# First-tile placement of the third query rotation, and a two-part layer-norm deviation (tiles 0 to 6, then tile 7) at the start of the feed-forward phase

A Trainium2 kernel in raw Bass, reviewed for correctness before it was run.

## The reference

~~~python
import numpy as np
import jax
import jax.numpy as jnp
def _softmax(x, axis=-1):
    return jax.nn.softmax(x, axis=axis)
def _gelu(x):
    return jax.nn.gelu(x, approximate=True)
def _silu(x):
    return jax.nn.silu(x)
def _sigmoid(x):
    return jax.nn.sigmoid(x)
def _layernorm(x, axis=-1, eps=1e-05):
    m = jnp.mean(x, axis=axis, keepdims=True)
    v = jnp.var(x, axis=axis, keepdims=True)
    return (x - m) / jnp.sqrt(v + eps)
def _scatter_add(tgt, idx, src, axis=0):
    return tgt.at[idx].add(src)
def _segment_sum(src, seg, n):
    return jax.ops.segment_sum(src, seg, n)
kernel_name = 'mk_seq_postln_d1_jaxref_r8_ed8a14'
def setup_inputs(seed: int=0):
    np.random.seed(seed)
    _w = jnp.asarray
    def _L0_attn_setup():
        import jax, jax.numpy as jnp
        import numpy as np
        H = 32
        KV = 8
        D = 128
        WINDOW = 128
        THETA = 10000.0
        def _rope_tables(seq_len, dtype=jnp.float32):
            inv_freq = 1.0 / THETA ** (jnp.arange(0, D, 2, dtype=jnp.float32) / D)
            t = jnp.arange(seq_len, dtype=jnp.float32)
            freqs = t[:, None] * inv_freq[None, :]
            emb = jnp.concatenate([freqs, freqs], axis=-1)
            return (jnp.cos(emb).astype(dtype), jnp.sin(emb).astype(dtype))
        def _rotate_half(x):
            x1, x2 = (x[..., :D // 2], x[..., D // 2:])
            return jnp.concatenate([-x2, x1], axis=-1)
        key = jax.random.key(seed)
        ks = jax.random.split(key, 5)
        B, S, E = (1, 256, 512)
        sc = 0.02
        return {'hidden_states': jax.random.normal(ks[0], (B, S, E), jnp.float32), 'Wq': jax.random.normal(ks[1], (H * D, E), jnp.float32) * sc, 'Wk': jax.random.normal(ks[2], (KV * D, E), jnp.float32) * sc, 'Wv': jax.random.normal(ks[3], (KV * D, E), jnp.float32) * sc, 'Wo': jax.random.normal(ks[4], (E, H * D), jnp.float32) * sc}
    _L0_attn_in = _L0_attn_setup()
    def _L0_ffn_setup():
        import jax, jax.numpy as jnp
        import numpy as np
        def sparsemax(z):
            E = z.shape[-1]
            z_sorted = -jnp.sort(-z, axis=-1)
            z_cum = jnp.cumsum(z_sorted, axis=-1)
            k = jnp.arange(1, E + 1, dtype=z.dtype)
            support = 1.0 + k * z_sorted > z_cum
            k_z = jnp.sum(support, axis=-1, keepdims=True)
            tau_sum = jnp.take_along_axis(z_cum, k_z.astype(jnp.int32) - 1, axis=-1)
            tau = (tau_sum - 1.0) / k_z.astype(z.dtype)
            return jnp.maximum(z - tau, 0.0)
        key = jax.random.key(seed)
        ks = jax.random.split(key, 6)
        B, S, D_IN, D_OUT, E, R = (8, 256, 512, 512, 8, 16)
        x = jax.random.normal(ks[0], (B, S, D_IN), dtype=jnp.float32)
        W_base = jax.random.normal(ks[1], (D_OUT, D_IN), dtype=jnp.float32) * D_IN ** (-0.5)
        b_base = jax.random.normal(ks[2], (D_OUT,), dtype=jnp.float32) * 0.01
        W_router = jax.random.normal(ks[3], (E, D_IN), dtype=jnp.float32) * D_IN ** (-0.5)
        b_router = jnp.zeros((E,), dtype=jnp.float32)
        lora_A = jax.random.normal(ks[4], (E, D_IN, R), dtype=jnp.float32) * D_IN ** (-0.5)
        lora_B = jnp.zeros((E, R, D_OUT), dtype=jnp.float32)
        return {'x': x, 'W_base': W_base, 'b_base': b_base, 'W_router': W_router, 'b_router': b_router, 'lora_A': lora_A, 'lora_B': lora_B}
    _L0_ffn_in = _L0_ffn_setup()
    _d = {'L0_attn_hidden_states': _L0_attn_in['hidden_states'], 'L0_attn_Wq': _L0_attn_in['Wq'], 'L0_attn_Wk': _L0_attn_in['Wk'], 'L0_attn_Wv': _L0_attn_in['Wv'], 'L0_attn_Wo': _L0_attn_in['Wo'], 'L0_ffn_W_base': _L0_ffn_in['W_base'], 'L0_ffn_b_base': _L0_ffn_in['b_base'], 'L0_ffn_W_router': _L0_ffn_in['W_router'], 'L0_ffn_b_router': _L0_ffn_in['b_router'], 'L0_ffn_lora_A': _L0_ffn_in['lora_A'], 'L0_ffn_lora_B': _L0_ffn_in['lora_B']}
    _x0 = _d['L0_attn_hidden_states']
    _d['L0_attn_hidden_states'] = jax.random.normal(jax.random.fold_in(jax.random.key(seed), 1), (2, 1024, 512), dtype=_x0.dtype)
    del _x0
    return _d
def reference(L0_attn_hidden_states, L0_attn_Wq, L0_attn_Wk, L0_attn_Wv, L0_attn_Wo, L0_ffn_W_base, L0_ffn_b_base, L0_ffn_W_router, L0_ffn_b_router, L0_ffn_lora_A, L0_ffn_lora_B):
    def _L0_attn_ref(hidden_states, Wq, Wk, Wv, Wo):
        import jax, jax.numpy as jnp
        import numpy as np
        H = 32
        KV = 8
        D = 128
        WINDOW = 128
        THETA = 10000.0
        def _rope_tables(seq_len, dtype=jnp.float32):
            inv_freq = 1.0 / THETA ** (jnp.arange(0, D, 2, dtype=jnp.float32) / D)
            t = jnp.arange(seq_len, dtype=jnp.float32)
            freqs = t[:, None] * inv_freq[None, :]
            emb = jnp.concatenate([freqs, freqs], axis=-1)
            return (jnp.cos(emb).astype(dtype), jnp.sin(emb).astype(dtype))
        def _rotate_half(x):
            x1, x2 = (x[..., :D // 2], x[..., D // 2:])
            return jnp.concatenate([-x2, x1], axis=-1)
        B, S, E = hidden_states.shape
        q = (hidden_states @ Wq.T).reshape(B, S, H, D).transpose(0, 2, 1, 3)
        k = (hidden_states @ Wk.T).reshape(B, S, KV, D).transpose(0, 2, 1, 3)
        v = (hidden_states @ Wv.T).reshape(B, S, KV, D).transpose(0, 2, 1, 3)
        cos, sin = _rope_tables(S, hidden_states.dtype)
        cos = cos[None, None]
        sin = sin[None, None]
        q = q * cos + _rotate_half(q) * sin
        k = k * cos + _rotate_half(k) * sin
        k = jnp.repeat(k, H // KV, axis=1)
        v = jnp.repeat(v, H // KV, axis=1)
        scores = jnp.einsum('bhqd,bhkd->bhqk', q, k) / jnp.sqrt(jnp.asarray(D, q.dtype))
        i = jnp.arange(S)[:, None]
        j = jnp.arange(S)[None, :]
        band = jnp.abs(i - j) < WINDOW
        scores = jnp.where(band[None, None], -jnp.inf, scores)
        attn = jax.nn.softmax(scores, axis=-1)
        out = jnp.einsum('bhqk,bhkd->bhqd', attn, v)
        out = out.transpose(0, 2, 1, 3).reshape(B, S, H * D)
        return out @ Wo.T
    def _L0_ffn_ref(x, W_base, b_base, W_router, b_router, lora_A, lora_B):
        import jax, jax.numpy as jnp
        import numpy as np
        def sparsemax(z):
            E = z.shape[-1]
            z_sorted = -jnp.sort(-z, axis=-1)
            z_cum = jnp.cumsum(z_sorted, axis=-1)
            k = jnp.arange(1, E + 1, dtype=z.dtype)
            support = 1.0 + k * z_sorted > z_cum
            k_z = jnp.sum(support, axis=-1, keepdims=True)
            tau_sum = jnp.take_along_axis(z_cum, k_z.astype(jnp.int32) - 1, axis=-1)
            tau = (tau_sum - 1.0) / k_z.astype(z.dtype)
            return jnp.maximum(z - tau, 0.0)
        base_out = jnp.einsum('bsd,od->bso', x, W_base) + b_base
        logits = jnp.einsum('bsd,ed->bse', x, W_router) + b_router
        weights = sparsemax(logits)
        h = jnp.einsum('bsd,edr->bser', x, lora_A)
        expert_out = jnp.einsum('bser,bse,ero->bso', h, weights, lora_B)
        return base_out + expert_out
    x = L0_attn_hidden_states
    x = _layernorm(x + _L0_attn_ref(x, L0_attn_Wq, L0_attn_Wk, L0_attn_Wv, L0_attn_Wo), axis=-1)
    x = _layernorm(x + _L0_ffn_ref(x, L0_ffn_W_base, L0_ffn_b_base, L0_ffn_W_router, L0_ffn_b_router, L0_ffn_lora_A, L0_ffn_lora_B), axis=-1)
    return x
_drawn_inputs = setup_inputs
def setup_inputs(seed=0):
    import zlib
    import numpy as np
    out = dict(_drawn_inputs(seed))
    spreads = {'L0_ffn_b_router': (0.0, 0.524), 'L0_ffn_lora_B': (0.0, 0.1)}
    factors = {'L0_attn_Wq': 8.0,
     'L0_attn_Wk': 8.0,
     'L0_attn_Wv': 2.724,
     'L0_attn_Wo': 2.689,
     'L0_ffn_b_base': 8.0}
    for name, (base, spread) in spreads.items():
        noise = np.random.default_rng([zlib.crc32(name.encode()), seed]).standard_normal(out[name].shape)
        drawn = base * np.exp(spread * noise) if base else spread * noise
        out[name] = jnp.asarray(drawn.astype(out[name].dtype))
    for name, factor in factors.items():
        out[name] = (out[name] * factor).astype(out[name].dtype)
    return out
~~~

## The kernel before

This version passed the check below.

Parts that the change does not touch are left out, as marked.

~~~python
from contextlib import ExitStack
import concourse.bass as bass
from concourse import mybir
from concourse.alu_op_type import AluOpType as ALU
ACT = mybir.ActivationFunctionType
AX = mybir.AxisListType
F32 = mybir.dt.float32
F32R = mybir.dt.float32r
BF16 = mybir.dt.bfloat16
P = 128
HEADS_PER_KV = 4
EPS = 1e-5
MASKED = -3.0e38
def score_chunks(i, tiles):
    first_bank = 3 if i in (2, 4) else 4
    start = (4 - first_bank) * P
    cuts = {0: [4, 3], 1: [4, 3], 2: [3, 2, 2], 3: [4, 3], 4: [3, 4], 5: [2, 2, 3], 6: [2, 2, 3], 7: [4, 3]}[i]
    chunks, t = [], 0
    for n in cuts:
        block = (i + 1 + t) % tiles
        assert block + n <= tiles + 1
        chunks.append((start + t * P, block, n))
# ... lines 23 to 25 left out
def attention_ffn(nc, xT, x, wqT, wkvT, woT, loraB, b_base, b_router, cosT, sinT, ranks, out):
    B, S, E = x.shape
    KV = woT.shape[0]
    H = HEADS_PER_KV
    D = wkvT.shape[2] // 2
    C = E // P
    T = S // P
    TV = T - 1
    KEYS = TV * P
    R = loraB.shape[0]
    NEXP = b_router.shape[0]
    RANK = R // NEXP
    HP = H * P
    SCALE = float(D) ** -0.5
    assert D == P and R == P and T == 8 and C == 4 and H == 4 and E == 512
    ctx = ExitStack()
    with ctx:
        def sb(name, shape, dt=F32):
            return ctx.enter_context(nc.sbuf_tensor(name, shape, dt))
        def sem(name):
            return ctx.enter_context(nc.semaphore(name))
# ... lines 47 to 82 left out
        row_inv = sb("row_inv", [P, 2, H])
        h_sb = sb("h_sb", [P, T, R + NEXP])
        bb = sb("bb", [P, E])
        small = sb("small", [P, 3 * T + 2 * NEXP + 4])
        stats = sb("stats", [P, T, 6])
        mv = sb("mv", [P, T, 2])
        std = sb("std", [P, T])
        rstd = sb("rstd", [P, T])
        mv2 = sb("mv2", [P, T, 2])
        std2 = sb("std2", [P, T])
        rstd2 = sb("rstd2", [P, T])
        z = sb("z", [P, T, NEXP])
        zs = sb("zs", [P, T, NEXP])
        zc = sb("zc", [P, T, NEXP])
        zk = sb("zk", [P, T, NEXP])
        zt = sb("zt", [P, T, NEXP])
        wts = sb("wts", [P, T, NEXP])
        kz, tau, rk = (small[:, i * T:(i + 1) * T] for i in range(3))
        br = small[:, 3 * T:3 * T + NEXP]
        rank = small[:, 3 * T + NEXP:3 * T + 2 * NEXP]
        eps = small[:, 3 * T + 2 * NEXP:3 * T + 2 * NEXP + 1]
        ps_s = ctx.enter_context(nc.psum_tensor("ps_s", [P, 2, 1024], F32))
        ps_t = ctx.enter_context(nc.psum_tensor("ps_t", [P, 2, 512], F32))
        ps_o = ctx.enter_context(nc.psum_tensor("ps_o", [P, 512], F32))
        ps_m = ctx.enter_context(nc.psum_tensor("ps_m", [P, 512], F32))
# ... lines 108 to 110 left out
        assert C * S + 6 * 4 * P <= 2 * H * KEYS
        first_rope = [(k_next[:, 0:512], rope_s[:]), (k_next[:, 512:1024], rope_a[:])] \
            + [(first_q[2 * i], first_q[2 * i + 1]) for i in range(3)]
        consts_in = sem("consts_in")
# ... lines 115 to 149 left out
        f_mean2 = sem("f_mean2")
        f_stat, f_std, f_rstd, f_norm = sem("f_stat"), sem("f_std"), sem("f_rstd"), sem("f_norm")
        f_turned, f_hi, f_lo, f_h, f_copied = (sem("f_turned"), sem("f_hi"), sem("f_lo"), sem("f_h"), sem("f_copied"))
        f_stats = sem("f_stats")
# ... lines 154 to 165 left out
        K_CUT = 5 * P
        def ffn_bank(i):
            return ps_s[:, i % 2, i // 2 % 2 * E:(i // 2 % 2 + 1) * E]
        CREDIT = 2
# ... lines 170 to 183 left out
        def tiles_of_batch(eng, b, tile):
            after = counts(eng, b, 0)
            tile(0, after(0), last=False, first=True)
            with eng.Fori(0, KV - 1) as kv:
                after = counts(eng, b, kv)
# ... lines 189 to 197 left out
        def _(sp):
            sp.dma_start(cos_sb[:], cosT).then_inc(consts_in, 16)
            sp.dma_start(sin_sb[:], sinT).then_inc(consts_in, 16)
            sp.dma_start(rank, ranks.rearrange("(a n) -> a n", a=1).broadcast_to([P, NEXP])).then_inc(consts_in, 16)
            sp.dma_start(br, b_router.rearrange("(a n) -> a n", a=1).broadcast_to([P, NEXP])).then_inc(consts_in, 16)
            sp.dma_start(bb[:], b_base.rearrange("(a n) -> a n", a=1).broadcast_to([P, E])).then_inc(consts_in, 16)
            def load(i, src):
# ... lines 205 to 242 left out
        def _(pool):
            nc.gpsimd.memset(ident[:], 0.0).then_inc(built, 1)
            nc.gpsimd.memset(mask_mid[:], 0.0).then_inc(built, 1)
            nc.gpsimd.memset(mask_end[:], 0.0).then_inc(built, 1)
            nc.gpsimd.memset(eps, EPS).then_inc(built, 1)
            pool.wait_ge(built, 4)
            nc.gpsimd.affine_select(out=ident[:], in_=ident[:], compare_op=ALU.not_equal, fill=1.0, base=0,
# ... lines 250 to 256 left out
            def split(i, loaded, hi, lo, width, hi_count):
                wait_apart(pool, stage_in[i], loaded)
                src = stage[i][:, 0:width]
                nc.gpsimd.tensor_scalar(hi, src, 1.0, 1.0, ALU.mult, ALU.mult).then_inc(w_hi_done, 1)
                pool.wait_ge(w_hi_done, hi_count)
                return nc.gpsimd.tensor_tensor(lo, src, hi.bitcast(F32), ALU.subtract)
            def chunks(t, a=0, z_=C):
                return t[:, a:z_].rearrange("p c n -> p (c n)")
            def norm(at, dn, j, h):
                wait_apart(pool, inverted, at(T * H, dn * T * H + j * H + h + 1))
                nc.gpsimd.tensor_scalar(p[:, j % 2, h, :], p[:, j % 2, h, :], row_inv[:, j % 2, h:h + 1], 1.0,
                                        ALU.mult, ALU.mult).then_inc(normed, 1)
            def times_sin(at, r, t0, tokens, heads, swapped=rope_s[:]):
                pool.wait_ge(rope_swapped, at(10, r + 1))
                s = swapped.rearrange("p (h t) -> p h t", h=heads)
                sn = sin_sb[:, t0:t0 + tokens].unsqueeze(1).broadcast_to([P, heads, tokens])
                nc.gpsimd.tensor_tensor(s, s, sn, ALU.mult).then_inc(rope_sin, 1)
            pool.sem_inc(opened, 1)
            with pool.Fori(0, B) as b:
# ... lines 276 to 283 left out
                at0 = counts(pool, b, 0)(0)
                times_sin(at0, 0, 0, 512, 1, first_rope[0][1])
                times_sin(at0, 1, 512, 512, 1, first_rope[1][1])
                times_sin(at0, 2, 0, 2 * P, 2, first_rope[2][1])
                times_sin(at0, 3, 0, 2 * P, 2, first_rope[3][1])
                for h in range(H):
                    norm(at0, 0, 0, h)
                times_sin(at0, 4, 2 * P, 2 * P, 2, first_rope[4][1])
                pool.wait_ge(v_proj, at0(2, 2))
                split(0, in0 + 16 * 3, chunks(wkv_hi), chunks(wkv_lo), 2 * HP, hi0 + 4).then_inc(wkv_split, 1)
                b4, b2_16 = pool.snap(b * 4), pool.snap(b * 32)
                def tile(g, at, last, first=False):
                    dn, j = following(g)
                    more = not (last and g == T - 1)
# ... lines 298 to 301 left out
                    if g == 0:
                        if not first:
                            pool.wait_ge(wo_ready, at(8, 0))
                        split(1, at(2, 2) * 16 + b2_16, chunks(wo_hi, 0, 2), chunks(wo_lo, 0, 2), 2 * HP,
# ... lines 306 to 334 left out
        def _(pe):
            def three(out_, a_hi, a_lo, b_hi, b_lo, first, last):
                nc.tensor.matmul(out_, a_hi, b_hi, start=first, stop=False)
                nc.tensor.matmul(out_, a_hi, b_lo, start=False, stop=False)
                return nc.tensor.matmul(out_, a_lo, b_hi, start=False, stop=last)
# ... lines 340 to 371 left out
            def turn_p(at, g, t):
# ... lines 373 to 379 left out
                mm.then_inc(pT_ready, 1)
            def times_v(at, g, t, first=False):
                k, j = g * TV + t, (g + 1 + t) % T
                if t == 0 and not first:
                    pe.wait_ge(oT_split, at(8, g))
                if g == 0 and t in (0, 3):
# ... lines 386 to 408 left out
            def projections_read(at, g, last):
# ... lines 410 to 419 left out
                else:
                    pe.wait_ge(rope_swapped, at(10, rope_slot(g - 1, "q", last) + 1))
            def tile(g, at, last, first=False):
                dn, j = following(g)
                more = not (last and g == T - 1)
                turn_p(at, g, 0)
                if not first:
                    times_v(at, g - 1, TV - 1)
                turn_p(at, g, 1)
                if more:
                    scores(at, dn, j, 0)
                    scores(at, dn, j, 1)
                times_v(at, g, 0, first)
                turn_p(at, g, 2)
                projections_read(at, g, last)
                if not first:
                    times_wo(at, g)
                if more:
# ... lines 438 to 444 left out
                if not last or g <= 4:
                    if g == 5:
                        pe.wait_ge(wq_split, at("nb", 2))
                    if not first:
                        pe.wait_ge(y_added, at(8, g))
                    project_q(ps_m[:], ((g + 3) // 2) % 4, (g + 1) % 2)
# ... lines 451 to 467 left out
            with pe.Fori(0, B) as b:
# ... lines 469 to 494 left out
                tiles_of_batch(pe, b, tile)
                atL = counts(pe, b, KV)(0)
                times_v(atL, -1, TV - 1)
                pe.wait_ge(y_added, atL(8, -1))
                times_wo(atL, 0)
                def turn_y(i):
                    pe.wait_ge(f_norm, b * T + i + 1)
                    if i == 0:
                        pe.wait_ge(pT_split, atL(T * TV, CREDIT))
                    if i >= 2:
                        pe.wait_ge(f_lo, b * T + i - 1)
# ... lines 506 to 509 left out
                def down(i):
                    pe.wait_ge(f_lo, b * T + i + 1)
                    if i == 0:
                        pe.wait_ge(wkv_split, (b + 1) * (KV + 1))
                        pe.wait_ge(y_added, atL(8, 0))
                    if i >= 2:
                        pe.wait_ge(f_copied, b * T + i - 1)
# ... lines 517 to 559 left out
        def _(act):
            def swap(at, r, bank):
                act.wait_ge(rope_cos, at(10, r + 1))
                dst = first_rope[r][1] if r < 5 else rope_s[:]
                if r >= 5:
                    act.wait_ge(rope_sum, at(10, r))
                nc.scalar.copy(dst[0:D // 2, :], bank[D // 2:D, :]).then_inc(half_swapped, 1)
                nc.scalar.copy(dst[D // 2:D, :], bank[0:D // 2, :]).then_inc(rope_swapped, 1)
            def q_high(at, r, pair, half):
                act.wait_ge(rope_sum, at(10, r + 1))
                src = first_rope[r][0] if r < 5 else rope_a[:]
                nc.scalar.copy(q_hi[:, pair % 2, 2 * half:2 * half + 2, :],
                               src.rearrange("p (h t) -> p h t", h=2)).then_inc(q_hi_done, 1)
# ... lines 573 to 579 left out
            def v_high(half):
                nc.scalar.copy(v_hi[:, 4 * half:4 * half + 4, :], v_next[:, 4 * half:4 * half + 4, :])\
                    .then_inc(v_hi_done, 1)
            def copy_vT(at, dn, half, bank):
                act.wait_ge(v_proj, at(2, 2 * dn + half + 1))
                if dn or half:
                    act.wait_ge(v_turned, at(2, 2 * dn + half))
                nc.scalar.copy(vT[:], bank).then_inc(vT_copied, 1)
            def copy_v(at, dn, half, bank):
                act.wait_ge(v_turned, at(2, 2 * dn + half + 1))
                if dn:
                    act.wait_ge(v_split, at(2, 2 * dn))
                nc.scalar.copy(v_next[:, 4 * half:4 * half + 4, :].rearrange("p k d -> p (k d)"), bank)\
                    .then_inc(v_copied, 1)
            def exp(at, dn, j, h):
                act.wait_ge(negated, at(T * H, dn * T * H + j * H + h + 1))
                nc.scalar.activation(p[:, j % 2, h, :], p[:, j % 2, h, :], ACT.Exp, bias=neg_max[:, j % 2, h:h + 1],
                                     scale=SCALE, accum_out=row_sum[:, j % 2, h:h + 1]).then_inc(exp_done, 1)
            def p_high(at, g, t):
                k = g * TV + t
                act.wait_ge(pT_ready, at(T * TV, k + 1))
                nc.scalar.copy(pT_hi[:, k % 2, :], ps_t[:, k % 2, :]).then_inc(pT_hi_done, 1)
            def o_high(at, g):
                act.wait_ge(o_ready, at(8, g))
                nc.scalar.copy(oT_hi[:], ps_o[:]).then_inc(oT_hi_done, 1)
            def tile(g, at, last, first=False):
                dn, j = following(g)
                more = not (last and g == T - 1)
                if not first:
                    o_high(at, g)
                p_high(at, g, 0)
                p_high(at, g, 1)
                if not last:
                    if g in (2, 3):
                        swap(at, rope_slot(g - 1, "k", last), ps_m)
                    elif g in (4, 6):
                        copy_vT(at, 1, (g - 4) // 2, ps_m[:])
                    elif g in (5, 7):
                        copy_v(at, 1, (g - 5) // 2, ps_m[:])
                if g == 0 and not first:
                    v_high(1)
                for h in range(H):
                    if more:
                        exp(at, dn, j, h)
                    if not last and g == 6 and h == 2:
                        act.wait_ge(s_ready, at(T * H, T * H))
                        k_high(at, rope_slot(2, "k", last), 0)
                    p_high(at, g, 2 + h)
                q = not last or g <= 4
                if q:
                    r = rope_slot(g, "q", last)
                    swap(at, r, ps_m)
                p_high(at, g, 6)
                if not last and g == 7:
                    act.wait_ge(v_used, at(1, 1))
                    act.wait_ge(v_copied, at(2, 4))
                    v_high(0)
                if not last and g == 6:
                    k_high(at, rope_slot(2, "k", last), 1)
                if q:
                    q_high(at, r, ((g + 3) // 2) % 4, (g + 1) % 2)
            act.wait_ge(built, 9)
            with act.Fori(0, B) as b:
                at0 = counts(act, b, 0)(0)
                for c in range(1, C):
                    act.wait_ge(xt_in[c], b * 16 + 16)
                    nc.scalar.copy(x_hi[:, c, :], x_raw[:, c * S:(c + 1) * S]).then_inc(xh_done, 1)
                swap(at0, 0, ps_m)
                swap(at0, 1, ps_o)
                swap(at0, 2, ps_t[:, 0, :])
                k_high(at0, 1, 0)
                q_high(at0, 2, 0, 0)
                swap(at0, 3, ps_t[:, 1, :])
                k_high(at0, 1, 1)
                q_high(at0, 3, 0, 1)
                copy_vT(at0, 0, 0, ps_m[:])
                for h in range(H):
                    exp(at0, 0, 0, h)
                copy_v(at0, 0, 0, ps_t[:, 0, :])
                copy_vT(at0, 0, 1, ps_o[:])
                act.wait_ge(v_copied, at0(2, 1))
                v_high(0)
                swap(at0, 4, ps_m)
                copy_v(at0, 0, 1, ps_o[:])
                act.wait_ge(v_copied, at0(2, 2))
                v_high(1)
                q_high(at0, 4, 1, 0)
                tiles_of_batch(act, b, tile)
                o_high(counts(act, b, KV)(0), 0)
                act.wait_ge(f_stat, b * T + T)
                nc.scalar.activation(std[:], mv[:, :, 1], ACT.Sqrt, bias=eps, scale=1.0).then_inc(f_std, 1)
                def h_copy(i):
                    act.wait_ge(f_h, b * T + i + 1)
                    nc.scalar.copy(h_sb[:, i, :], (ps_m, ps_o)[i % 2][:, 0:R + NEXP]).then_inc(f_copied, 1)
                for i in range(T):
                    act.wait_ge(f_turned, b * T + i + 1)
                    nc.scalar.copy(x_hi[:, :, i * P:(i + 1) * P],
                                   ps_t[:, i % 2, :].rearrange("p (c t) -> p c t", c=C)).then_inc(f_hi, 1)
                    if i >= 1:
                        h_copy(i - 1)
                h_copy(T - 1)
                def std_2(i):
                    act.wait_ge(f_stat2, b * T + i + 1)
                    nc.scalar.activation(std2[:, i:i + 1], mv2[:, i, 1:2], ACT.Sqrt, bias=eps, scale=1.0)\
                        .then_inc(f_std2, 1)
                def store(i):
                    act.wait_ge(f_mean2, b * T + i + 1)
                    nc.scalar.activation(y[:, i, :], y[:, i, :], ACT.Identity, bias=mv2[:, i, 0:1],
                                         scale=rstd2[:, i:i + 1]).then_inc(f_done, 1)
                    act.wait_ge(f_done, b * T + i + 1)
                    act.dma_start(out[bass.ds(b, 1), i * P:(i + 1) * P, :].rearrange("a s e -> (a s) e"),
                                  y[:, i, :]).then_inc(stored, 16)
                for i in range(T):
                    act.wait_ge(f_gT, b * T + i + 1)
                    if i >= 2:
                        act.wait_ge(f_out, b * T + i - 1)
                    nc.scalar.copy(oT_hi[:, (i % 2) * P:(i % 2 + 1) * P], ps_t[:, i % 2, 0:P]).then_inc(f_gT_hi, 1)
                    if i >= 2:
                        std_2(i - 2)
                    if i >= 3:
                        store(i - 3)
                std_2(T - 2)
                store(T - 3)
                std_2(T - 1)
                store(T - 2)
                store(T - 1)
        @block.vector
        def _(dve):
            def times_cos(at, r, q_before, bank, t0, tokens, heads):
                dst = first_rope[r][0] if r < 5 else rope_a[:]
                if r >= 5:
                    dve.wait_ge(rope_sum, at(10, r))
# ... lines 712 to 714 left out
                nc.vector.tensor_tensor(dst.rearrange("p (h t) -> p h t", h=heads),
                                        bank.rearrange("p (h t) -> p h t", h=heads), cs, ALU.mult)\
                    .then_inc(rope_cos, 1)
            def rotated(at, r, dst):
                dve.wait_ge(rope_cos, at(10, r + 1))
                dve.wait_ge(rope_sin, at(10, r + 1))
                a, s = first_rope[r] if r < 5 else (rope_a[:], rope_s[:])
                nc.vector.tensor_tensor(dst, a, s, ALU.add).then_inc(rope_sum, 1)
            def q_low(at, qn, r, pair, half):
                dve.wait_ge(rope_sum, at(10, r + 1))
                dve.wait_ge(q_hi_done, at(8, qn + 1))
                sl = (slice(None), pair % 2, slice(2 * half, 2 * half + 2), slice(None))
                src = first_rope[r][0] if r < 5 else rope_a[:]
                nc.vector.tensor_tensor(q_lo[sl], src.rearrange("p (h t) -> p h t", h=2),
                                        q_hi[sl].bitcast(F32), ALU.subtract).then_inc(q_split, 1)
            def k_low(at, dn, r, part):
                dve.wait_ge(rope_sum, at(10, r + 1))
                dve.wait_ge(k_hi_done, at(2, 2 * dn + part + 1))
                a, z_ = (0, K_CUT) if part == 0 else (K_CUT, S)
                if part:
                    nc.vector.tensor_tensor(k_lo[:, S:S + P], k_next[:, 0:P], k_hi[:, S:S + P].bitcast(F32),
                                            ALU.subtract)
                nc.vector.tensor_tensor(k_lo[:, a:z_], k_next[:, a:z_], k_hi[:, a:z_].bitcast(F32), ALU.subtract)\
                    .then_inc(k_split, 1)
            def v_low(at, dn, half):
                dve.wait_ge(v_hi_done, at(2, 2 * dn + half + 1))
                sl = (slice(None), slice(4 * half, 4 * half + 4), slice(None))
                nc.vector.tensor_tensor(v_lo[sl], v_next[sl], v_hi[sl].bitcast(F32), ALU.subtract)\
                    .then_inc(v_split, 1)
            def mask_max(at, dn, j, h):
# ... lines 745 to 750 left out
                                               row_max[:, j % 2, h:h + 1]).then_inc(masked, 1)
                dve.wait_ge(masked, at(T * H, u + 1))
                nc.vector.tensor_scalar(neg_max[:, j % 2, h:h + 1], row_max[:, j % 2, h:h + 1], -SCALE, None,
                                        ALU.mult).then_inc(negated, 1)
            def invert(at, dn, j, h):
                dve.wait_ge(exp_done, at(T * H, dn * T * H + j * H + h + 1))
                nc.vector.reciprocal(row_inv[:, j % 2, h:h + 1], row_sum[:, j % 2, h:h + 1]).then_inc(inverted, 1)
            def p_low(at, g, t):
                k = g * TV + t
                dve.wait_ge(pT_hi_done, at(T * TV, k + 1))
                nc.vector.tensor_tensor(pT_lo[:, k % 2, :], ps_t[:, k % 2, :], pT_hi[:, k % 2, :].bitcast(F32),
                                        ALU.subtract).then_inc(pT_split, 1)
            def add_y(at, g):
                i = (g - 1) % T
                dve.wait_ge(wo_ready, at(8, g))
                nc.vector.tensor_tensor(y[:, i, :], ps_m[:], y[:, i, :], ALU.add).then_inc(y_added, 1)
            def o_low(at, g):
                dve.wait_ge(oT_hi_done, at(8, g))
                nc.vector.tensor_tensor(oT_lo[:], ps_o[:], oT_hi[:].bitcast(F32), ALU.subtract)\
                    .then_inc(oT_split, 1)
            def tile(g, at, last, first=False):
                dn, j = following(g)
                more = not (last and g == T - 1)
                keys = not last and g in (2, 3)
                if keys:
                    rk_ = rope_slot(g - 1, "k", last)
                    times_cos(at, rk_, 3 + g, ps_m[:], (g - 2) * 512, 512, 1)
                if not first:
                    o_low(at, g)
                p_low(at, g, 0)
                if more:
                    mask_max(at, dn, j, 0)
                p_low(at, g, 1)
                if g == 0 and not first:
                    v_low(at, 0, 1)
                if more:
                    mask_max(at, dn, j, 1)
                p_low(at, g, 2)
                if more:
                    invert(at, dn, j, 0)
                    mask_max(at, dn, j, 2)
                if not first:
                    add_y(at, g)
                    if last and g >= 2:
                        dve.wait_ge(y_added, at(8, g - 1))
                        tile_stats(g - 2)
                if more:
                    invert(at, dn, j, 1)
                p_low(at, g, 3)
                if more:
                    mask_max(at, dn, j, 3)
                    invert(at, dn, j, 2)
                if keys:
                    rotated(at, rk_, k_next[:, (g - 2) * 512:(g - 1) * 512])
                p_low(at, g, 4)
                q = not last or g <= 4
                pair, half = ((g + 3) // 2) % 4, (g + 1) % 2
                if q:
                    r = rope_slot(g, "q", last)
                    times_cos(at, r, 3 + g, ps_m[:], pair * 2 * P, 2 * P, 2)
                if more:
                    invert(at, dn, j, 3)
                p_low(at, g, 5)
                if not last and g == 6:
                    k_low(at, 1, rope_slot(2, "k", last), 0)
                p_low(at, g, 6)
                if q:
                    rotated(at, r, rope_a[:])
                if not last and g == 7:
                    v_low(at, 1, 0)
                if not last and g == 6:
                    k_low(at, 1, rope_slot(2, "k", last), 1)
                if q:
                    q_low(at, 3 + g, r, pair, half)
            def tile_stats(i):
                nc.vector.bn_stats(stats[:, i, :], y[:, i, :]).then_inc(f_stat1, 1)
            LINKS = NEXP + 13
            def feed_forward(b):
                links = [0]
                def step(ins):
                    links[0] += 1
                    ins.then_inc(chain, 1)
                    wait_apart(dve, chain, b * LINKS + links[0])
                atL = counts(dve, b, KV)(0)
                o_low(atL, 0)
                dve.wait_ge(y_added, atL(8, -1))
                tile_stats(T - 2)
                wait_apart(dve, f_stat1, b * T + T - 1)
                for i in range(T - 1):
                    nc.vector.bn_aggr(mv[:, i, :], stats[:, i, :]).then_inc(f_stat, 1)
                add_y(atL, 0)
                dve.wait_ge(y_added, atL(8, 0))
                tile_stats(T - 1)
                wait_apart(dve, f_stat1, b * T + T)
                nc.vector.bn_aggr(mv[:, T - 1, :], stats[:, T - 1, :]).then_inc(f_stat, 1)
                dve.wait_ge(f_std, b + 1)
                step(nc.vector.reciprocal(rstd[:], std[:]))
                def normalise(i):
                    nc.vector.tensor_scalar(y[:, i, :], y[:, i, :], mv[:, i, 0:1], rstd[:, i:i + 1], ALU.subtract,
                                            ALU.mult).then_inc(f_norm, 1)
                normalise(0)
                normalise(1)
                for i in range(T):
                    if i + 2 < T:
                        normalise(i + 2)
                    dve.wait_ge(f_hi, b * T + i + 1)
                    s = (slice(None), slice(None), slice(i * P, (i + 1) * P))
                    nc.vector.tensor_tensor(x_lo[s], ps_t[:, i % 2, :].rearrange("p (c t) -> p c t", c=C),
                                            x_hi[s].bitcast(F32), ALU.subtract).then_inc(f_lo, 1)
                def each(v):
                    return v.unsqueeze(1).broadcast_to([P, T, NEXP])
                def per_tile(v):
                    return v.unsqueeze(2).broadcast_to([P, T, NEXP])
                dve.wait_ge(f_copied, b * T + T)
                step(nc.vector.tensor_tensor(z[:], h_sb[:, :, R:R + NEXP], each(br), ALU.add))
                for i in range(T):
                    ins = nc.vector.max(zs[:, i, :], z[:, i, :])
                step(ins)
                step(nc.vector.tensor_copy(zc[:, :, 0:1], zs[:, :, 0:1]))
                for k in range(1, NEXP):
                    step(nc.vector.tensor_tensor(zc[:, :, k:k + 1], zc[:, :, k - 1:k], zs[:, :, k:k + 1], ALU.add))
                step(nc.vector.tensor_tensor(zk[:], zs[:], each(rank), ALU.mult))
                step(nc.vector.tensor_scalar(zk[:], zk[:], 1.0, None, ALU.add))
                step(nc.vector.tensor_tensor(zt[:], zk[:], zc[:], ALU.is_gt))
                step(nc.vector.tensor_reduce(kz, zt[:], AX.X, ALU.add))
                step(nc.vector.tensor_tensor(zt[:], each(rank), per_tile(kz), ALU.is_equal))
                step(nc.vector.tensor_tensor(zt[:], zt[:], zc[:], ALU.mult))
                nc.vector.reciprocal(rk, kz)
                step(nc.vector.tensor_reduce(tau, zt[:], AX.X, ALU.add))
                step(nc.vector.scalar_tensor_tensor(tau, tau, -1.0, rk, ALU.add, ALU.mult))
                step(nc.vector.tensor_tensor(wts[:], z[:], per_tile(tau), ALU.subtract))
                step(nc.vector.tensor_scalar(wts[:], wts[:], 0.0, None, ALU.max))
                assert links[0] == LINKS, links
                def gate(i):
                    if i >= 2:
                        dve.wait_ge(f_gT, b * T + i - 1)
                    nc.vector.tensor_tensor(gated[:, i % 2, :].rearrange("p (e r) -> p e r", e=NEXP),
                                            h_sb[:, i, 0:R].rearrange("p (e r) -> p e r", e=NEXP),
                                            wts[:, i, :].unsqueeze(2).broadcast_to([P, NEXP, RANK]),
                                            ALU.mult).then_inc(f_gated, 1)
                def gated_low(i):
                    dve.wait_ge(f_gT_hi, b * T + i + 1)
                    s = slice((i % 2) * P, (i % 2 + 1) * P)
                    nc.vector.tensor_tensor(oT_lo[:, s], ps_t[:, i % 2, 0:P], oT_hi[:, s].bitcast(F32),
                                            ALU.subtract).then_inc(f_gT_lo, 1)
                def add(i):
                    dve.wait_ge(f_out, b * T + i + 1)
# ... lines 898 to 904 left out
                def finish(i):
                    dve.wait_ge(f_std2, b * T + i + 1)
                    nc.vector.reciprocal(rstd2[:, i:i + 1], std2[:, i:i + 1]).then_inc(f_rstd2, 1)
                    dve.wait_ge(f_rstd2, b * T + i + 1)
                    nc.vector.tensor_scalar(mv2[:, i, 0:1], mv2[:, i, 0:1], rstd2[:, i:i + 1], -1.0,
                                            ALU.mult, ALU.mult).then_inc(f_mean2, 1)
                gate(0)
                gate(1)
# ... lines 913 to 924 left out
            dve.wait_ge(consts_in, 16 * 5)
            with dve.Fori(0, B) as b:
                at0 = counts(dve, b, 0)(0)
                wait_apart(dve, xt_in[0], b * 16 + 16)
                nc.vector.tensor_copy(x_hi[:, 0, :], x_raw[:, 0:S]).then_inc(x0_done, 1)
                for c in range(C):
                    if c == 0:
                        dve.wait_ge(x0_done, b + 1)
                    else:
                        dve.wait_ge(xh_done, b * (C - 1) + c)
                    nc.vector.tensor_tensor(x_lo[:, c, :], x_raw[:, c * S:(c + 1) * S], x_hi[:, c, :].bitcast(F32),
                                            ALU.subtract).then_inc(xl_done, 1)
                times_cos(at0, 0, 0, ps_m[:], 0, 512, 1)
                times_cos(at0, 1, 0, ps_o[:], 512, 512, 1)
                rotated(at0, 0, first_rope[0][0])
                times_cos(at0, 2, 0, ps_t[:, 0, :], 0, 2 * P, 2)
                rotated(at0, 1, first_rope[1][0])
                k_low(at0, 0, 1, 0)
                rotated(at0, 2, first_rope[2][0])
                times_cos(at0, 3, 0, ps_t[:, 1, :], 0, 2 * P, 2)
                q_low(at0, 0, 2, 0, 0)
                k_low(at0, 0, 1, 1)
                rotated(at0, 3, first_rope[3][0])
                q_low(at0, 1, 3, 0, 1)
                for h in range(H):
                    mask_max(at0, 0, 0, h)
                    if h:
                        invert(at0, 0, 0, h - 1)
                invert(at0, 0, 0, H - 1)
                v_low(at0, 0, 0)
                times_cos(at0, 4, 0, ps_m[:], 2 * P, 2 * P, 2)
                v_low(at0, 0, 1)
                rotated(at0, 4, first_rope[4][0])
                q_low(at0, 2, 4, 1, 0)
                dve.wait_ge(y_in, b * 16 + 16)
                tiles_of_batch(dve, b, tile)
                feed_forward(b)
def program(nc, ins, out_shape):
    args = [nc.dram_tensor(f"in_{k}", a.shape, mybir.dt.from_np(a.dtype), kind="ExternalInput").ap()
            for k, a in ins.items()]
    out = nc.dram_tensor("out", out_shape, F32, kind="ExternalOutput").ap()
    attention_ffn(nc, *args, out)
def kernel(**inputs):
    import numpy as np
    import concourse.bacc as bacc
    from concourse.bass_utils import run_bass_kernel_spmd
    a = {k: np.asarray(v) for k, v in inputs.items()}
    x, wq, wk, wv = (a["L0_attn_" + k] for k in ("hidden_states", "Wq", "Wk", "Wv"))
    B, S, E = x.shape
    D, KV = 128, wk.shape[0] // 128
    turned = lambda w: w.reshape(KV, w.shape[0] // KV, E).transpose(0, 2, 1)
    lora_a = a["L0_ffn_lora_A"]
    NEXP, _, RANK = lora_a.shape
    down = np.zeros((1, E, 2 * D), np.float32)
    down[0, :, 0:NEXP * RANK] = lora_a.transpose(1, 0, 2).reshape(E, NEXP * RANK)
    down[0, :, NEXP * RANK:NEXP * RANK + NEXP] = a["L0_ffn_W_router"].T
    exponent = (np.arange(0, D, 2, dtype=np.float32) / np.float32(D)).astype(np.float32)
    power = np.power(10000.0, exponent.astype(np.float64)).astype(np.float32)
    inverse = (np.float32(1.0) / power).astype(np.float32)
    angle = (np.arange(S, dtype=np.float32)[None, :] * inverse[:, None]).astype(np.float64)
    cos, sin = np.cos(angle).astype(np.float32), np.sin(angle).astype(np.float32)
    ins = {
        "xT": x.transpose(0, 2, 1),
        "x": x,
        "wqT": np.concatenate([turned(wq), a["L0_ffn_W_base"].T[None]], 0),
        "wkvT": np.concatenate([np.concatenate([turned(wk), turned(wv)], 2), down], 0),
        "woT": a["L0_attn_Wo"].T.reshape(KV, 4 * D, E),
        "loraB": a["L0_ffn_lora_B"].reshape(NEXP * RANK, E),
        "b_base": a["L0_ffn_b_base"],
        "b_router": a["L0_ffn_b_router"],
        "cosT": np.concatenate([cos, cos], 0),
        "sinT": np.concatenate([-sin, sin], 0),
        "ranks": np.arange(1, NEXP + 1, dtype=np.float32),
    }
    ins = {k: np.ascontiguousarray(v) for k, v in ins.items()}
# ... lines 1000 to 1004 left out
~~~

## The change

The change shortens two serial stretches of each batch. The rotation and high/low split of the query block for pair 1, half 0 move from the prologue into the first attention tile, because no score reads them before tile 2. After attention, the standard deviation of the first seven token tiles is computed without waiting for the last output projection. Normalising and transposing can then start while tile 7 is still being added and measured.

~~~diff
--- before.py
+++ after.py
@@ -608,8 +608,10 @@
                 if not first:
                     o_high(at, g)
                 p_high(at, g, 0)
                 p_high(at, g, 1)
+                if first:
+                    q_high(at, 4, 1, 0)
                 if not last:
                     if g in (2, 3):
                         swap(at, rope_slot(g - 1, "k", last), ps_m)
                     elif g in (4, 6):
@@ -662,20 +664,24 @@
                 swap(at0, 4, ps_m)
                 copy_v(at0, 0, 1, ps_o[:])
                 act.wait_ge(v_copied, at0(2, 2))
                 v_high(1)
-                q_high(at0, 4, 1, 0)
                 tiles_of_batch(act, b, tile)
                 o_high(counts(act, b, KV)(0), 0)
-                act.wait_ge(f_stat, b * T + T)
-                nc.scalar.activation(std[:], mv[:, :, 1], ACT.Sqrt, bias=eps, scale=1.0).then_inc(f_std, 1)
+                act.wait_ge(f_stat, b * T + T - 1)
+                nc.scalar.activation(std[:, 0:T - 1], mv[:, 0:T - 1, 1], ACT.Sqrt, bias=eps, scale=1.0)\
+                    .then_inc(f_std, 1)
                 def h_copy(i):
                     act.wait_ge(f_h, b * T + i + 1)
                     nc.scalar.copy(h_sb[:, i, :], (ps_m, ps_o)[i % 2][:, 0:R + NEXP]).then_inc(f_copied, 1)
                 for i in range(T):
                     act.wait_ge(f_turned, b * T + i + 1)
                     nc.scalar.copy(x_hi[:, :, i * P:(i + 1) * P],
                                    ps_t[:, i % 2, :].rearrange("p (c t) -> p c t", c=C)).then_inc(f_hi, 1)
+                    if i == 0:
+                        act.wait_ge(f_stat, b * T + T)
+                        nc.scalar.activation(std[:, T - 1:T], mv[:, T - 1, 1:2], ACT.Sqrt, bias=eps, scale=1.0)\
+                            .then_inc(f_std, 1)
                     if i >= 1:
                         h_copy(i - 1)
                 h_copy(T - 1)
                 def std_2(i):
@@ -779,13 +785,17 @@
                     o_low(at, g)
                 p_low(at, g, 0)
                 if more:
                     mask_max(at, dn, j, 0)
+                if first:
+                    rotated(at, 4, first_rope[4][0])
                 p_low(at, g, 1)
                 if g == 0 and not first:
                     v_low(at, 0, 1)
                 if more:
                     mask_max(at, dn, j, 1)
+                if first:
+                    q_low(at, 2, 4, 1, 0)
                 p_low(at, g, 2)
                 if more:
                     invert(at, dn, j, 0)
                     mask_max(at, dn, j, 2)
@@ -823,35 +833,38 @@
                 if q:
                     q_low(at, 3 + g, r, pair, half)
             def tile_stats(i):
                 nc.vector.bn_stats(stats[:, i, :], y[:, i, :]).then_inc(f_stat1, 1)
-            LINKS = NEXP + 13
+            LINKS = NEXP + 14
             def feed_forward(b):
                 links = [0]
                 def step(ins):
                     links[0] += 1
                     ins.then_inc(chain, 1)
                     wait_apart(dve, chain, b * LINKS + links[0])
                 atL = counts(dve, b, KV)(0)
-                o_low(atL, 0)
                 dve.wait_ge(y_added, atL(8, -1))
                 tile_stats(T - 2)
                 wait_apart(dve, f_stat1, b * T + T - 1)
                 for i in range(T - 1):
                     nc.vector.bn_aggr(mv[:, i, :], stats[:, i, :]).then_inc(f_stat, 1)
+                o_low(atL, 0)
+                dve.wait_ge(f_std, 2 * b + 1)
+                step(nc.vector.reciprocal(rstd[:, 0:T - 1], std[:, 0:T - 1]))
+                def normalise(i):
+                    nc.vector.tensor_scalar(y[:, i, :], y[:, i, :], mv[:, i, 0:1], rstd[:, i:i + 1], ALU.subtract,
+                                            ALU.mult).then_inc(f_norm, 1)
+                normalise(0)
+                normalise(1)
                 add_y(atL, 0)
                 dve.wait_ge(y_added, atL(8, 0))
                 tile_stats(T - 1)
                 wait_apart(dve, f_stat1, b * T + T)
                 nc.vector.bn_aggr(mv[:, T - 1, :], stats[:, T - 1, :]).then_inc(f_stat, 1)
-                dve.wait_ge(f_std, b + 1)
-                step(nc.vector.reciprocal(rstd[:], std[:]))
-                def normalise(i):
-                    nc.vector.tensor_scalar(y[:, i, :], y[:, i, :], mv[:, i, 0:1], rstd[:, i:i + 1], ALU.subtract,
-                                            ALU.mult).then_inc(f_norm, 1)
-                normalise(0)
-                normalise(1)
                 for i in range(T):
+                    if i == 1:
+                        dve.wait_ge(f_std, 2 * b + 2)
+                        step(nc.vector.reciprocal(rstd[:, T - 1:T], std[:, T - 1:T]))
                     if i + 2 < T:
                         normalise(i + 2)
                     dve.wait_ge(f_hi, b * T + i + 1)
                     s = (slice(None), slice(None), slice(i * P, (i + 1) * P))
@@ -953,10 +966,8 @@
                 invert(at0, 0, 0, H - 1)
                 v_low(at0, 0, 0)
                 times_cos(at0, 4, 0, ps_m[:], 2 * P, 2 * P, 2)
                 v_low(at0, 0, 1)
-                rotated(at0, 4, first_rope[4][0])
-                q_low(at0, 2, 4, 1, 0)
                 dve.wait_ge(y_in, b * 16 + 16)
                 tiles_of_batch(dve, b, tile)
                 feed_forward(b)
 def program(nc, ins, out_shape):
~~~

## The check

The check is the build for the chip, then a run in the instruction-level simulator with its race detector on. The run must end, and the outputs must be finite and agree with the reference within bounds. The ways it can end:

A. it passes
B. a data race: two accesses to the same memory (SBUF, PSUM or DRAM) that nothing orders, a PSUM bank conflict among them
C. a semaphore race: a wait that different increments can meet, or an increment or clear that is not ordered with a wait and can change what the wait sees
D. deadlock or hang: instructions wait on each other for ever, whether the build finds the cycle, the simulator stops, or the run times out
E. NaN or inf turns up in an output or on the way
F. wrong values: finite, but they differ from the reference by more than the check allows
G. a read of memory that was never written or still holds another tile's data, or an access out of bounds
H. the build refuses the kernel: no space, an operand or instruction that the hardware rules do not allow, or a check of the builder such as low-precision accumulation
I. the chip stops the program with an error

## The review, before the run

**Rotation scratch inside `p` (highest risk).** Slot 4 of `first_rope` is `first_q[4]`, `first_q[5]`. The assert `C * S + 6 * 4 * P <= 2 * H * KEYS` reads 4096 + 3072 <= 7168, so these pieces appear to fill the tail of `p`. With that layout, which is in omitted lines, `first_q[4]` is columns 6144–6656 and `first_q[5]` is 6656–7168.

In the first tile `mask_max` writes `p[:, 1, h, :]`:
- h=0 is 3584–4480.
- h=1 is 4480–5376.
- h=2 is 5376–6272.
- h=3 is 6272–7168.

Only h=2 and h=3 touch slot 4. The new vector order is mask 0, `rotated`, mask 1, `q_low`, `p_low` 2, `invert` 0, mask 2. Both early masks miss the slot.

ScalarE's read in `q_high` is closed because `q_low` waits `q_hi_done` at 3 before mask 2. Pool's product is closed by the `rope_sin` wait at 5 in `rotated`.

What remains is VectorE against itself: `q_low` reads 6144–6656, then mask 2 writes 6144–6272. No visible semaphore says `q_low` has finished. Before the change, `p_low(0, 0)` through PE to `s_ready` probably gave that order. The Trainium skill's PSUM page states that the VectorE queue is strict FIFO, and its VectorE page reports the same-engine hazard for read-after-write. A later in-order write behind a read should stand. This place deserves the least trust, since `times_cos` does take a self-wait on `rope_sum`.

**Deadlock in the first tile.**
- ScalarE does `p_high` 0 and 1, then waits `rope_sum` 5.
- VectorE reaches that after `p_low` 0 (needs `p_high` 0) and mask 0 (needs score h=0 of tile 1).
- PE issues `turn_p` 0, `turn_p` 1 and scores 0 and 1 first.
- Tile 1 uses pair 0, so it needs `q_split` 2, given in the prologue.

A hidden wait for 3 in `scores` would close a cycle, but the data does not call for one. Tile 2 is the first reader of pair 1.

**Counts.** `rope_sum` 5, `q_hi_done` 3 and `q_split` 3 are still produced before slot 5's increments, on the same engines and in the same order. `if first` runs once per batch.

**`f_stat`, `f_std`.** Seven `bn_aggr` increments satisfy `b * T + T - 1`. VectorE then waits `2 * b + 1` before it can make the eighth. The second activation waits `b * T + T` and gives `2 * b + 2`, awaited at i=1, before `normalise(7)` at i=5. There are two increments per batch and one producer. The slices `std[:, 0:T - 1]` and `std[:, T - 1:T]` are disjoint, and so are the matching `mv` elements.

**`chain`.** Two reciprocals, three steps through the copy, NEXP-1 sums and ten more steps give NEXP + 14, which equals `LINKS`.

**Tail deadlock.** `o_low` needs only `o_high`, which precedes ScalarE's `f_stat` wait. `add_y` needs `times_wo`, which PE issues before `turn_y`. ScalarE's second `f_stat` wait follows `f_hi` 1 and needs nothing later from ScalarE.

**PSUM.** `turn_y` may now precede `add_y`. It writes `ps_t`, whose old readers are closed by the `pT_split` wait. `ps_m` is protected by `pe.wait_ge(y_added, atL(8, 0))` in `down(0)`. `ps_o` is free once `times_wo` has consumed `o_low`'s result.

**`y`.** `normalise(0)` and `normalise(1)` follow the `f_stat1` wait at `b * T + T - 1`. Tile 7 is a separate slice, and it is normalised only after its own addition and statistics.

**`x_hi`.** ScalarE overwrites it only after `f_turned`, which follows every attention projection in PE order.

**Numerics and reads.** The arithmetic is unchanged. Every element of `std`, `rstd` and `mv` is written before it is read. Shapes are [P, 7] and [P, 1] on both sides.

**Build.** `2 * b + 1` puts the integer on the left, where visible code writes `b * T`. Ordinary operator support should cover it.

Chances: A 66%, B 19%, C 2%, D 6%, E 1%, F 2%, G 1%, H 2%, I 1%.

Forecast: A.

## The result

The version failed with a data race.

~~~text
RaceCondition: Single-core race (core 0)
WRITE(p) without proper synchronization with prior op READ(p) which is DVE instruction #47, but this WRITE is only synchronized with DVE instructions through #45.
Prior Instruction I-5593 : DVE TensorTensor wait:S[q_hi_done]>=R[DVE_tmp_5590] out=[dt.float32r@q_lo_set+1024:[[2048, 128], [1, 512]]] in=[dt.float32@p_set+6144:[[7168, 128], [1, 512]], dt.float32@q_hi_set+1024:[[2048, 128], [1, 512]]] op=AluOpType.subtract  update:S[q_split]++1
Current Instruction I-5604 : DVE TENSOR_TENSOR_REDUCE_ADD_MAX out=[dt.float32@p_set+5376:[[7168, 128], [1, 896]], dt.float32@row_max_set+6:[[8, 128], [1, 1]]] in=[dt.float32@ps_s_set:[[2048, 128], [1, 896]], dt.bfloat16@mask_mid_set:[[896, 128], [1, 896]], -300000000000000000000000000000000000000, 1] isa_opcode=174 verify=True op_name=TENSOR_TENSOR_REDUCE_ADD_MAX rd1_en=True subdim=0 shape=CustomDveShape.TTSS imm2=0.0 row=1 perf_max=0 stateful=False 
~~~

## The repair

A later version passed the same check. Against the failing version:

~~~diff
--- before.py
+++ after.py
@@ -792,18 +792,20 @@
                 if g == 0 and not first:
                     v_low(at, 0, 1)
                 if more:
                     mask_max(at, dn, j, 1)
                 if first:
                     q_low(at, 2, 4, 1, 0)
                 p_low(at, g, 2)
                 if more:
                     invert(at, dn, j, 0)
+                    if first:
+                        dve.wait_ge(q_split, at(8, 3))
                     mask_max(at, dn, j, 2)
                 if not first:
                     add_y(at, g)
                     if last and g >= 2:
                         dve.wait_ge(y_added, at(8, g - 1))
                         tile_stats(g - 2)
                 if more:
                     invert(at, dn, j, 1)
                 p_low(at, g, 3)
~~~

## Why

**The fault.** The change moves the last `q_low` of the prologue into the first tile:

`if first:` / `q_low(at, 2, 4, 1, 0)`

It now stands after `mask_max(at, dn, j, 1)` and before `mask_max(at, dn, j, 2)`.

Its source is `first_rope[4][0]`, which is a piece of `p`. The tool gives that read as `p_set+6144`, 512 elements, so columns 6144 to 6656.

The write is given as `p_set+5376`, 896 elements, so columns 5376 to 6272. Its second output is `row_max_set+6`. With four heads per row that is `j % 2 = 1`, `h = 2`, so the write is `mask_max(at, dn, j, 2)` of the first tile. The two overlap in columns 6144 to 6272, 128 columns on every partition.

Both instructions run on VectorE. For this pair the check did not take queue order as an ordering: it wants a wait that proves the earlier instruction complete. `q_low` reports completion only through `.then_inc(q_split, 1)`. Between it and head 2's mask the vector code has `p_low(at, g, 2)` and `invert(at, dn, j, 0)`. Their visible waits are on `pT_hi_done` and `exp_done`, which ScalarE raises.

Of VectorE's visible waits on its own work before that mask, the one that reaches furthest is inside head 1's `mask_max`: `dve.wait_ge(masked, at(T * H, u + 1))`. It proves head 1's mask complete, which precedes `q_low` in the queue. The wait on `rope_sum` at the start of `q_low` comes later but reaches only to `rotated`, which is earlier still. This fits "only synchronized with DVE instructions through #45", with `q_low` at #47 and head 1's `neg_max` multiply between. The tool does not name #45, so that identification is a reading of the order.

**Why the earlier version passed.** There `q_low(at0, 2, 4, 1, 0)` stood in the prologue, before `tiles_of_batch`. The first tile's masks of heads 0 and 1 came after it, and each waited on its own `masked` increment. The message counts synchronisation "through" an instruction number, so waiting for either mask also covered the earlier `q_low`. Moving `q_low` past head 1's mask lost that incidental cover.

**The repair.** It adds, before head 2's mask:

`if first:` / `dve.wait_ge(q_split, at(8, 3))`

In each batch `q_low` runs twice in the prologue and a third time in the first tile. The third increment is therefore the one awaited. The semaphore is raised when the subtraction completes, so the mask cannot start its write before the read has ended. This is a real ordering, not a silenced check. It cannot hang, since `q_low` stands earlier in the same queue and does not depend on head 2's mask.

The same wait also precedes head 3's mask. That mask writes columns 6272 to 7168 and meets the rest of `q_low`'s source as well as slot 4's sine half.

`rotated` needs nothing more. `q_low` starts with `dve.wait_ge(rope_sum, at(10, r + 1))`, which waits for it.

**What is unrelated.** The repair touches nothing in the two-part `std`, the `f_std` counts, `LINKS` or the moved `o_low`. The repaired version passed with them unchanged. Placing `q_low` before head 1's mask should also restore the old cover (not run).

**Not settled.** The check stopped at the first race. No run shows whether the values would have been wrong without the wait.

## On a chip

Probably only the checker objects, though nothing shown settles it. The Trainium skill's page "VectorE: DVE Perf Modes" measures stale data for a read that follows a write without a semaphore, and reports that one intervening VectorE instruction removes it. Here a write follows a read, a case the page does not measure, and the code puts `p_low(at, g, 2)` and a reciprocal between the two.

## The review in hindsight

The review found the exact pair and the exact columns: "`q_low` reads 6144–6656, then mask 2 writes 6144–6272". It added that "No visible semaphore says `q_low` has finished", and called this the place deserving the least trust. It still chose A and gave B 19%.

The step that went wrong is "A later in-order write behind a read should stand." It assumed that the strict FIFO order of the queue counts as ordering for the race detector. The kernel hints otherwise: VectorE waits on its own increments in `mask_max` (`masked`), `q_low` (`rope_sum`) and `add_y`'s callers (`y_added`). Those waits stand ahead of reads; a hint for a write behind a read is the one the review named, the `rope_sum` wait in `times_cos` before it overwrites `rope_a`, which an earlier `rotated` read.

The review also credited the old safety to a path through PE with "probably". That path runs partly through omitted lines and may hold as well, but a nearer cause was in plain sight. The first tile's masks of heads 0 and 1 each wait on `masked`, and both used to follow `q_low`. Listing VectorE's self-waits between `q_low` and head 2's mask, before and after the move, shows two visible ones before and none after. For a detector that does not accept queue order, that points to B.

The counts and the feed-forward tail were judged right, as the passing repair shows.

## What to carry to other kernels

When an instruction is moved later on its own engine, list the waits that stood between it and the next instruction to touch the same bytes, and see which of them still follow it. A wait on a later instruction of the same engine can cover an earlier read by accident, and a move past that wait removes the cover. This race detector did not accept queue order alone for a write behind a read, so where scratch space overlaps a live buffer, check for a wait that proves the reader complete before the write.
